# A change to a kernel

A Trainium2 kernel in raw Bass for eight cores. Each change is traced through the code before it is run; then its result is given, and at the end why.

## The inputs

The reference program's inputs, by name, type and shape, before any split over the cores:

~~~text
L0_attn_x: float32 [4, 4096, 2048]
L0_attn_Wq: float32 [2048, 2048]
L0_attn_bq: float32 [2048]
L0_attn_Wk: float32 [2048, 2048]
L0_attn_bk: float32 [2048]
L0_attn_Wv: float32 [2048, 2048]
L0_attn_bv: float32 [2048]
L0_attn_Wo: float32 [2048, 2048]
L0_attn_bo: float32 [2048]
L0_ffn_ln_w: float32 [2048]
L0_ffn_ln_b: float32 [2048]
L0_ffn_W1: float32 [8192, 2048]
L0_ffn_b1: float32 [8192]
L0_ffn_W2: float32 [2048, 8192]
L0_ffn_b2: float32 [2048]
~~~

## The kernel

This version passes the check below. Parts that the changes do not touch are left out, as marked.

~~~python
import math
import numpy as np
import concourse.bass as bass
import concourse.mybir as mybir
F32 = mybir.dt.float32
BF16 = mybir.dt.bfloat16
I32 = mybir.dt.int32
I16 = mybir.dt.int16
I8 = mybir.dt.int8
AF = mybir.ActivationFunctionType
ALU = mybir.AluOpType
AX = mybir.AxisListType
B, S, E, H, D = 4, 4096, 2048, 16, 128
F1 = 8192
T = 2048
KT = E // 128
INVSQ = 1.0 / math.sqrt(D)
EPS = 1e-5
QCLAMP = 2.0 ** -40
EXPMASK = 0x7F800000
INVBASE = 254 << 23
EXPMASK16 = 0x7F80
INVBASE16 = 254 << 7
MAGIC = 12582912.0
RSQ_SEED = 0x5F3759DF
SQ_SEED = 0x1FBD1DF5
GUARD = 1.06
UNITS = ([("V", 0, 0), ("V", 1, 0), ("K", 0, 0), ("Q", 0, 0), ("V", 2, 0), ("K", 1, 0), ("Q", 1, 0),
          ("K", 2, 0), ("Q", 2, 0), ("K", 3, 0), ("Q", 3, 0), ("V", 3, 0)]
         + [("V", 0, 1), ("K", 0, 1), ("K", 1, 1), ("V", 1, 1), ("K", 2, 1), ("K", 3, 1), ("V", 2, 1), ("V", 3, 1)])
PERIODS = [(u, b) for b in range(4) for u in (0, 1)]
for _u in range(2, len(UNITS)):
    PERIODS += [(_u, b) for b in (range(4) if UNITS[_u][2] == 0 else range(4, 8))]
NP_ = len(PERIODS)
NE = 4 * NP_
USLOT = [0, 1, 2] + [k % 2 for k in range(len(UNITS) - 3)]
UUSE = [sum(1 for w in range(u) if USLOT[w] == USLOT[u]) for u in range(len(UNITS))]
ULAST = [max(p for p in range(NP_) if PERIODS[p][0] == u) for u in range(len(UNITS))]
NQ = 128
def period_of(kind, g, b):
    u = UNITS.index((kind, g, 0 if b < 4 else 1))
    return PERIODS.index((u, b))
def pe_order():
    tiles = {}
    for p, (u, b) in enumerate(PERIODS):
        if u == 0:
            tiles[("before", p)] = range(4 * b, 4 * b + 4)
        if u == 4:
            tiles[("after", p)] = [16 + 2 * b, 17 + 2 * b]
        if u == 11:
            tiles[("after", p)] = [24 + 2 * b, 25 + 2 * b]
    due = None
    for p, (u, b) in enumerate(PERIODS):
        for i in tiles.get(("before", p), ()):
            yield ("T", i)
        for s in range(4):
            yield ("E", 4 * p + s)
            if s == 1 and due is not None:
                yield ("N", due)
                due = None
        if UNITS[u][0] != "V":
            due = p
        for i in tiles.get(("after", p), ()):
            yield ("T", i)
ORDER = list(pe_order())
QAFTER = {}
def _spread():
    slack, done = 0.0, 0
    first = 4 * ULAST[2] + 3
    for n, (what, i) in enumerate(ORDER):
        if what == "E":
            slack += 3.5 - (0.0 if UNITS[PERIODS[i // 4][0]][0] == "V" else 2.4)
            if i < first:
                slack = 0.0
        elif what == "T":
            slack -= 5.0
        elif what == "N":
            slack -= 0.7
        if slack >= 9.3:
            QAFTER[n] = 1
            done += 1
            slack -= 9.3
    return done
QA = _spread()
NC_, ND_ = 14, (9, 5, 4)
NB_ = NQ - QA - NC_ - sum(ND_)
QB = QA + NB_
assert QB % 2 == 0 and QB >= 64
VW = 130
XSLOT = [i % 4 if i < 16 else i % 2 for i in range(32)]
XUSE = [sum(1 for w in range(i) if XSLOT[w] == XSLOT[i]) for i in range(32)]
XPREV = [max([w for w in range(i) if XSLOT[w] == XSLOT[i]], default=None) for i in range(32)]
LASTQ = max(u for u in range(12) if UNITS[u][0] != "V")
def b_chunk(gq):
    return (gq + 1) * NB_ // 64 > gq * NB_ // 64
F1_ORDER = [("F1", 0, 0), ("F1", 0, 1), ("F1", 1, 0), ("F2", 0), ("F1", 1, 1), ("F1", 2, 0), ("F2", 1),
            ("F1", 2, 1), ("F1", 3, 0), ("F2", 2), ("F1", 3, 1), ("F2", 3)]
HALVES = [x[1:] for x in F1_ORDER if x[0] == "F1"]
# ... lines 99 to 101 left out
GSLOT = {(0, 0): 0, (0, 1): 1, (1, 0): 2, (1, 1): 0, (2, 0): 1, (2, 1): 2, (3, 0): 0, (3, 1): 1}
def build():
    nc = bass.Bass("TRN2", target_bir_lowering=False)
    sems = {}
    def sem(name):
        if name not in sems:
            sems[name] = nc.alloc_semaphore(name)
        return sems[name]
    def din(name, shape, dtype=F32):
        return nc.dram_tensor(name, shape, dtype, kind="ExternalInput").ap()
# ... lines 112 to 130 left out
    outT = nc.dram_tensor("outT", [KT, 128, T], F32, kind="ExternalOutput").ap()
    def dtmp(name, shape, dtype):
        return nc.dram_tensor(name, shape, dtype, kind="Internal").ap()
    k_t = dtmp("k_t", [H, 128, S], BF16)
    q_t = dtmp("q_t", [H, 128, T], BF16)
    v_h = dtmp("v_h", [H, 128, 32 * VW], BF16)
    xn_h = dtmp("xn_h", [T, E], BF16)
    xnT_h = dtmp("xnT_h", [KT, 128, T], BF16)
    xlq_h = dtmp("xlq_h", [T, E], BF16)
    w1q = dtmp("w1q", [64, 128, KT * 128], BF16)
# ... lines 141 to 145 left out
    def const(name, shape, dtype):
        size = int(np.prod(shape[1:])) * (2 if dtype in (BF16, I16) else 4)
        t = nc.alloc_sbuf_tensor_at(name, shape, dtype, offset=top[0])
        top[0] += (size + 31) // 32 * 32
        return t
    ident = const("ident", [128, 128], BF16)
    ones = const("ones", [128, 128], BF16)
    bq_s = const("bq_s", [128, H], F32)
    bk_s = const("bk_s", [128, H], F32)
# ... lines 155 to 158 left out
    boe = const("boe", [128, KT], F32)
# ... lines 160 to 168 left out
    pam = const("pam", [128, 128], BF16)
# ... lines 170 to 172 left out
    KB = 1024
    def at(name, shape, dtype, kb):
        return nc.alloc_sbuf_tensor_at(name, shape, dtype, offset=R0 + int(kb * KB))
    xnt = at("xnt", [128, 6, KT, 512], BF16, 0)
# ... lines 177 to 182 left out
    xnb = at("xnb", [128, 2, E], BF16, 168)
    stage = at("stage", [128, 2, 4, 4 * VW], BF16, 176)
    sq = at("sq", [128, 4, 512], BF16, 184.125)
# ... lines 186 to 202 left out
    lnb = at("lnb", [128, E], F32, 196)
    qout2 = at("qout2", [128, 32, 128], BF16, 152)
    xtt = at("xtt", [128, 4, 512], F32, 168)
    acs = at("acs", [128, 2, 512], F32, 176)
    gsl = [at(f"g_{i}", [128, 32, 512], BF16, 32 * i) for i in range(3)]
    xlt = [at("xlt_a", [128, KT, 512], BF16, 96), at("xlt_b", [128, KT, 512], BF16, 168)]
    w1t = at("w1t", [128, 6, KT, 128], BF16, 112)
    w2t = at("w2t", [128, 4, 32, 128], BF16, 136)
    g1 = at("g1", [128, 2, 2, 512], BF16, 184)
    xft = at("xft", [128, 2, 512], BF16, 188)
# ... lines 213 to 216 left out
    psum = nc.alloc_psum_tensor("psum", [128, 8, 512], F32)
    def bk(i):
        return psum[:, i, :]
    def av_part(s):
        return psum[:, 4 + 2 * s:6 + 2 * s, 0:2 * VW].rearrange("p b (j c) -> p b j c", c=VW)
    def at_part(s):
        return psum[:, 4 + 2 * s:6 + 2 * s, 384:512].bitcast(BF16)
    def tp_half(n):
        return psum[:, 5 + n % 2, :].bitcast(BF16)
    def v_evict_count(e):
        a = sum(1 for x in range(e + 1) if UNITS[PERIODS[x // 4][0]][0] == "V")
        return a, e + 1 - a
    EV = [v_evict_count(e) for e in range(NE)]
    def is_v(e):
        return UNITS[PERIODS[e // 4][0]][0] == "V"
    def wait_evicted(eng, e):
        if is_v(e):
            eng.wait_ge(sem("s_vev"), EV[e][0])
        else:
            eng.wait_ge(sem("v_rope"), EV[e][1])
    def wait_stored(eng, p):
        eng.wait_ge(sem(f"st_done{p % 2}"), 16 * (p // 2 + 1))
    NORMS = [i for what, i in ORDER if what == "N"]
    NCOL = {}
    for p in range(NP_):
        kind, g, _ = UNITS[PERIODS[p][0]]
# ... lines 243 to 246 left out
    def bcast_mid(a2d, n, m):
        return bass.AP(a2d.tensor, a2d.offset, [a2d.ap[0], [0, n], [1, m]])
    def bcast_in(a2d, n, m):
        return bass.AP(a2d.tensor, a2d.offset, [a2d.ap[0], [1, n], [0, m]])
    def chunk_src(c):
        src = w1h if c < 64 else w2h
        c = c % 64
        return src[c // 2, :, (c % 2) * 2048:(c % 2 + 1) * 2048]
    NQK = sum(1 for e in range(NE) if not is_v(e))
    with nc.Block() as blk:
        @blk.gpsimd
        def _(g):
            g.memset(ones[:], 1.0).then_inc(sem("g_ones"), 1)
            g.dma_start(ident[:], eye).then_inc(sem("c_id"), 16)
            def load_unit(u):
                kind, grp, _ = UNITS[u]
                src = {"V": wv_u, "K": wk_u, "Q": wq_u}[kind]
                s = USLOT[u]
                for k4 in range(4):
                    g.dma_start(wsl[s][:, 4 * k4:4 * k4 + 4, :],
                                src[grp, :, k4 * 2048:(k4 + 1) * 2048]).then_inc(sem(f"w_ld{s}"), 16)
            load_unit(0)
            for dst, src, name in ((bq_s, bqT, "c_bq"), (bk_s, bkT, "c_bk"), (bv_s, bvT, "c_bv"),
                                   (bo_s, boT, "c_bo"), (b1_s, b1T, "c_b1"), (b2_s, b2T, "c_b2")):
                g.dma_start(dst[:], src).then_inc(sem(name), 16)
            g.wait_ge(sem("s_xn"), 2)
            load_unit(1)
            g.wait_ge(sem("s_xn"), 6)
            load_unit(2)
            g.dma_start(cosb[:], cosT[:, 0:T]).then_inc(sem("c_cos"), 16)
            g.dma_start(ssb[:], ssT[:, 0:T]).then_inc(sem("c_ss"), 16)
            def rope_sum(e, nr):
                p = e // 4
                g.wait_ge(sem("v_rope"), nr + 1)
                if e % 4 == 0 and p >= 2:
                    wait_stored(g, p - 2)
                g.tensor_tensor(stage[:, p % 2, e % 4, 0:512], t1[:, nr % 2, :], t2[:, nr % 2, :],
                                ALU.add).then_inc(sem("v_st"), 1)
            after = {}
            for u in range(3, len(UNITS)):
# ... lines 287 to 294 left out
                    g.wait_ge(sem("t_e"), e + 1)
# ... lines 296 to 305 left out
                    g.wait_ge(sem("s_sq"), NQK)
                    g.dma_start(nall[:].rearrange("p a b -> p (a b)"), nsrc).then_inc(sem("nm_ld"), 16)
            def load_wo(wu):
                for k4 in range(4):
                    g.dma_start(wos[wu % 2][:, 4 * k4:4 * k4 + 4, :],
                                wo_u[wu, :, k4 * 2048:(k4 + 1) * 2048]).then_inc(sem(f"wo_ld{wu % 2}"), 16)
            g.wait_ge(sem("t_e"), NE)
# ... lines 313 to 315 left out
            def load_q(c):
                if c >= NQ:
                    return
                g.dma_start(qin[:, c % 2, :], chunk_src(c)).then_inc(sem(f"q_ldp{c % 2}"), 16)
            def after_q(c):
                g.wait_ge(sem("v_q"), c + 1)
                if c % 2 == 1:
                    et, gg = divmod(c // 2 - 32, 2)
                    g.dma_start(w2q[et, :, gg * 4096:(gg + 1) * 4096],
                                qout2[:].rearrange("p a b -> p (a b)")).then_inc(sem("q_st2"), 16)
                load_q(c + 2)
# ... lines 327 to 335 left out
            for r in range(64 + 1):
                if r < 64:
                    tb, et = r // 16, r % 16
                    tok = slice(tb * 512, (tb + 1) * 512)
                    if r == 0:
                        for p in range(2):
                            g.wait_ge(sem(f"ac_st{p}"), 16 * 32)
                        g.wait_ge(sem("xnt_st"), 16 * 4)
                    if r >= 2:
                        g.wait_ge(sem("v_out"), r - 1)
                    g.dma_start(xft[:, r % 2, :], xnT_h[et, :, tok]).then_inc(sem(f"xf_ld{r % 2}"), 16)
                    g.dma_start(acl[:, r % 2, :], acc_h[et, :, tok]).then_inc(sem(f"ac_ld{r % 2}"), 16)
                if r >= 1:
                    q = r - 1
# ... lines 350 to 355 left out
        def _(sy):
            def load_x(i):
                if XPREV[i] is not None:
                    sy.wait_ge(sem("s_xn"), XPREV[i] + 1)
                sy.dma_start(xb[XSLOT[i]][:], xs[i * 128:(i + 1) * 128, :]).then_inc(sem(f"x_ld{XSLOT[i]}"), 16)
            def load_q(c):
                if c >= QB + 2:
                    return
                if c < 2:
                    sy.wait_ge(sem("t_e"), 4 * ULAST[2] + 4)
                sy.dma_start(qin[:, c % 2, :], chunk_src(c)).then_inc(sem(f"q_ld{c % 2}"), 16)
            def after_q(c):
                sy.wait_ge(sem("v_q"), c + 1)
                if c % 2 == 1:
                    if c < 64:
                        pair = c // 2
                        for s in range(2):
                            dst = w1q[2 * pair + s].rearrange("(a b) x -> b a x", a=2)
                            src = qout[64 * s:64 * s + 64].rearrange("b (a x) o -> b a (x o)", a=2)
                            sy.dma_start(dst, src).then_inc(sem("q_st"), 16)
                    else:
                        et, gg = divmod(c // 2 - 32, 2)
                        sy.dma_start(w2q[et, :, gg * 4096:(gg + 1) * 4096],
                                     qout[:].rearrange("p a b -> p (a b)")).then_inc(sem("q_st"), 32)
                load_q(c + 2)
# ... lines 381 to 394 left out
            def load_head0():
                sy.wait_ge(sem("s_tp"), 64)
                sy.wait_ge(sem("xn_st0"), 16 * 8)
                sy.wait_ge(sem("xn_st1"), 16 * 8)
                load_head(0)
            for i in range(4):
                load_x(i)
            c = 0
            for n, (what, i) in enumerate(ORDER):
                if what == "T" and i + 4 < 16:
                    load_x(i + 4)
                elif what == "T" and 14 <= i and i + 2 < 32:
                    load_x(i + 2)
# ... lines 408 to 410 left out
                for _ in range(QAFTER.get(n, 0)):
                    after_q(c)
                    c += 1
                if what == "E" and i == 4 * ULAST[17] + 3:
                    load_head0()
            sy.wait_ge(sem("t_e"), NE)
            load_head(1)
            for par in range(2):
                sy.wait_ge(sem(f"st_done{par}"), 16 * (NP_ // 2))
            sy.wait_ge(sem("v_st"), NQK)
            sy.wait_ge(sem("s_sq"), NQK)
            sy.wait_ge(sem("v_cn"), 1)
            def load_p(m):
                if m >= 2:
                    sy.wait_ge(sem("v_prep"), m - 1)
                sy.dma_start(xp[:, m % 2, :], xn_h[m * 128:(m + 1) * 128, :]).then_inc(sem(f"p_ld{m % 2}"), 16)
            load_p(0)
            load_p(1)
            sy.dma_start(lnw[:], lnw_t).then_inc(sem("c_lnw"), 16)
            sy.dma_start(lnb[:], lnb_t).then_inc(sem("c_lnb"), 16)
            for gq in range(64):
# ... lines 432 to 436 left out
                if gq % 4 == 3:
                    m = gq // 4
                    sy.wait_ge(sem("v_prep"), m + 1)
                    sy.dma_start(xlq_h[m * 128:(m + 1) * 128, :], xq[:]).then_inc(sem("xlq_st"), 16)
                    if m + 2 < 16:
                        load_p(m + 2)
            assert c == QB
            def load_xlt(tb):
                if tb == 1:
                    sy.wait_ge(sem("v_c"), 64)
                    sy.wait_ge(sem("ac_st0"), 16 * 32)
                    sy.wait_ge(sem("ac_st1"), 16 * 32)
                if tb >= 2:
                    sy.wait_ge(sem("t_f"), 64 * (tb - 1))
                for kt in range(KT):
                    sy.dma_start(xlt[tb % 2][:, kt, :],
                                 xlq_h[tb * 512:(tb + 1) * 512, kt * 128:(kt + 1) * 128],
                                 transpose=True).then_inc(sem(f"xl_ld{tb % 2}"), 16)
            def load_w1(f):
                t_, a = HALVES[f // 32]
                ot = a * 32 + f % 32
                if f >= 6:
                    sy.wait_ge(sem("t_f"), f - 5)
                sy.dma_start(w1t[:, f % 6].rearrange("p a b -> p (a b)"),
                             w1q[ot]).then_inc(sem(f"w1_ld{f % 6}"), 16)
            def load_w2(m):
                r, a = F2_SEQ[m]
                et = r % 16
                if m >= 4:
                    sy.wait_ge(sem("t_w2"), m - 3)
                sy.dma_start(w2t[:, m % 4].rearrange("p a b -> p (a b)"),
                             w2q[et, :, a * 4096:(a + 1) * 4096]).then_inc(sem(f"w2_ld{m % 4}"), 16)
            def load_xt(n):
                wu, tb, e4 = n // 16, (n // 4) % 4, n % 4
                if n >= 4:
                    sy.wait_ge(sem("v_c"), n - 3)
                sy.dma_start(xtt[:, n % 4, :],
                             xT[wu * 4 + e4, :, tb * 512:(tb + 1) * 512]).then_inc(sem(f"xt_ld{n % 4}"), 16)
            sy.wait_ge(sem("t_p"), 1024)
            sy.wait_ge(sem("v_av"), 64)
            for n in range(4):
                load_xt(n)
            sy.wait_ge(sem("xlq_st"), 16 * 16)
            load_xlt(0)
            sy.wait_ge(sem("q_st"), 32 * (QB // 2))
            for f in range(6):
                load_w1(f)
            for n in range(4, 64):
                load_xt(n)
            load_xlt(1)
            f = m = 0
            for step in F1_ORDER:
                if step[0] == "F1":
                    for _ in range(32):
                        if f >= 6:
                            load_w1(f)
                        f += 1
                else:
                    if step[1] == 0:
                        sy.wait_ge(sem("q_st2"), 16 * ((NQ - QB) // 2))
                    if step[1] + 2 < 4:
                        load_xlt(step[1] + 2)
                    for _ in range(32):
                        load_w2(m)
                        m += 1
        @blk.tensor
        def _(t):
            t.wait_ge(sem("c_id"), 16)
            t.wait_ge(sem("g_ones"), 1)
            ntp = 0
            for what, i in ORDER:
                if what == "T":
                    t.wait_ge(sem("s_xn"), i + 1)
                    for hf in range(2):
                        if ntp >= 2:
                            t.wait_ge(sem("s_tp"), ntp - 1)
                        dst = tp_half(ntp)
                        for k in range(8):
# ... lines 515 to 520 left out
                    t.wait_ge(sem("s_sq"), 4 * (k + 1))
# ... lines 522 to 532 left out
                    t.wait_ge(sem("s_tp"), 2 * (4 * b + 4))
# ... lines 534 to 543 left out
                    mm.then_inc(sem("t_e"), 1)
            for e in range(NE - 5, NE):
                wait_evicted(t, e)
            def back(gq):
                t.wait_ge(sem("v_an"), gq + 1)
                for j in range(4):
                    mm = t.transpose(at_part(gq % 2)[:, j // 2, (j % 2) * 128:(j % 2 + 1) * 128],
                                     an[:, gq % 2, j, :], ident[:])
                mm.then_inc(sem("t_at"), 1)
# ... lines 553 to 584 left out
            def bias_part(wu):
                if wu == 0:
                    t.wait_ge(sem("c_bv"), 16)
                if wu < 2:
                    t.wait_ge(sem("v_av"), 64)
                else:
                    t.wait_ge(sem("v_boe"), wu - 1)
                for e4 in range(4):
                    for kt in range(KT):
                        mm = t.matmul(psum[:, 6 + wu % 2, e4:e4 + 1], wos[wu % 2][:, kt, e4 * 128:(e4 + 1) * 128],
                                      bv_s[:, kt:kt + 1], start=(kt == 0), stop=(kt == KT - 1))
                mm.then_inc(sem("t_bv"), 1)
# ... lines 597 to 621 left out
            RING = [6, 7, 4, 5, 0, 1, 2, 3]
            ev = []
            f = m = 0
            def wait_bank(n):
                if n < 2:
                    t.wait_ge(sem("v_boe"), 3 + n)
                elif n < 8:
                    t.wait_ge(sem("v_c"), 59 + n - 2)
                else:
                    kind, k = ev[n - 8]
                    t.wait_ge(sem("s_e1" if kind == "F1" else "s_e2"), k + 1)
            for step in F1_ORDER:
                if step[0] == "F1":
                    tb = step[1]
                    t.wait_ge(sem(f"xl_ld{tb % 2}"), 256 * (tb // 2 + 1))
                    for _ in range(32):
                        n = len(ev)
                        wait_bank(n)
                        t.wait_ge(sem(f"w1_ld{f % 6}"), 16 * (f // 6 + 1))
                        for kt in range(KT):
                            mm = t.matmul(bk(RING[n % 8]), w1t[:, f % 6, kt, :], xlt[tb % 2][:, kt, :],
                                          start=(kt == 0), stop=(kt == KT - 1))
                        mm.then_inc(sem("t_f"), 1)
                        ev.append(("F1", f))
                        f += 1
                else:
                    tb = step[1]
                    first = len(ev)
                    for r, a in F2_PARTS[tb]:
# ... lines 651 to 656 left out
                        for k in range(32):
                            mm = t.matmul(bk(RING[n % 8]), w2t[:, m % 4, k, :], gsl[GSLOT[(tb, a)]][:, k, :],
                                          start=(a == 0 and k == 0), stop=(a == 1 and k == 31))
                        mm.then_inc(sem("t_w2"), 1)
                        m += 1
        @blk.scalar
        def _(sc):
            def normalize(i):
                sc.wait_ge(sem("v_ln"), i + 1)
                if i >= 2:
                    sc.wait_ge(sem("t_tp"), 2 * (i - 1))
                    if i - 2 < 16:
                        sc.wait_ge(sem(f"xn_st{i % 2}"), 16 * ((i - 2) // 2 + 1))
                sc.activation(xnb[:, i % 2, :], xb[XSLOT[i]][:], AF.Identity,
                              bias=stt[:, i % 2, 7:8], scale=stt[:, i % 2, 4:5]).then_inc(sem("s_xn"), 1)
                if i < 16:
                    sc.wait_ge(sem("s_xn"), i + 1)
                    sc.dma_start(xn_h[i * 128:(i + 1) * 128, :], xnb[:, i % 2, :]).then_inc(sem(f"xn_st{i % 2}"), 16)
            def square(e, k):
                sc.wait_ge(sem("v_st"), k + 1)
                if k % 4 == 0 and k >= 4:
                    sc.wait_ge(sem("t_n"), k // 4)
                p = e // 4
                sc.activation(sq[:, k % 4, :], stage[:, p % 2, e % 4, 0:512], AF.Square).then_inc(sem("s_sq"), 1)
                if e % 4 == 3:
                    kind, grp, _ = UNITS[PERIODS[p][0]]
                    b = PERIODS[p][1]
                    dst = (k_t if kind == "K" else q_t)[4 * grp:4 * grp + 4, :, b * 512:(b + 1) * 512]
                    sc.dma_start(dst.rearrange("h d t -> d h t"),
                                 stage[:, p % 2, :, 0:512]).then_inc(sem(f"st_done{p % 2}"), 16)
            normalize(0)
            normalize(1)
            ntp = nv = nk = non = 0
            late = []
            for what, i in ORDER:
                if what == "T":
                    b = i // 4
                    for hf in range(2):
                        sc.wait_ge(sem("t_tp"), ntp + 1)
                        if b >= 6 and i % 4 == 0 and hf == 0:
                            last = max(p for p in range(NP_) if PERIODS[p][1] == b - 6)
                            sc.wait_ge(sem("t_e"), 4 * last + 4)
                            if b - 6 < 4:
                                sc.wait_ge(sem("xnt_st"), 16 * (b - 5))
                        sc.activation(xnt[:, b % 6, 8 * hf:8 * hf + 8, (i % 4) * 128:(i % 4 + 1) * 128],
                                      tp_half(ntp).rearrange("p (a c) -> p a c", c=128),
                                      AF.Copy).then_inc(sem("s_tp"), 1)
                        ntp += 1
                    if i % 4 == 3 and b < 4:
                        sc.wait_ge(sem("s_tp"), ntp)
                        if b >= 1:
                            sc.wait_ge(sem("xnt_st"), 16 * b)
                        sc.dma_start(xnT_h[:, :, b * 512:(b + 1) * 512].rearrange("a p t -> p a t"),
                                     xnt[:, b, :, :]).then_inc(sem("xnt_st"), 16)
                    if i + 2 < 32:
                        normalize(i + 2)
                elif what == "E":
                    e = i
                    if late:
                        square(late.pop(), nk)
                        nk += 1
                    if is_v(e):
                        p = e // 4
                        sc.wait_ge(sem("t_e"), e + 1)
                        if e % 4 == 0 and p >= 2:
                            wait_stored(sc, p - 2)
# ... lines 723 to 734 left out
                        if e % 4 == 3:
# ... lines 736 to 738 left out
                            sc.dma_start(v_h[4 * grp:4 * grp + 4, :, b * 4 * VW:(b + 1) * 4 * VW].rearrange("h p x -> p h x"),
                                         stage[:, p % 2]).then_inc(sem(f"st_done{p % 2}"), 16)
                    else:
                        late.append(e)
            assert not late
            sc.wait_ge(sem("v_cn"), 1)
            for gp in range(1024):
                h = gp // 64
# ... lines 747 to 749 left out
                sc.activation(pt[:, gp % 6, :], psum[:, 2 * (gp % 2):2 * (gp % 2) + 2, :].rearrange("p a b -> p (a b)"),
                              AF.Exp, bias=cneg[:, h:h + 1], scale=INVSQ).then_inc(sem("s_p"), 1)
            for n in range(64):
                wu, tb, e4 = n // 16, (n // 4) % 4, n % 4
                sc.wait_ge(sem("v_c"), n + 1)
                sc.dma_start(acc_h[wu * 4 + e4, :, tb * 512:(tb + 1) * 512],
                             acs[:, n % 2, :]).then_inc(sem(f"ac_st{n % 2}"), 16)
            RING = [6, 7, 4, 5, 0, 1, 2, 3]
            sc.wait_ge(sem("c_b1"), 16)
            sc.wait_ge(sem("c_b2"), 16)
            n = f = r = 0
            for step in F1_ORDER:
                if step[0] == "F1":
# ... lines 763 to 766 left out
                    for j in range(32):
                        pr = (f // 2) % 2
                        sc.wait_ge(sem("t_f"), f + 1)
                        ot = half[1] * 32 + j
                        sc.activation(g1[:, pr, f % 2, :], bk(RING[n % 8]), AF.Identity,
                                      bias=b1_s[:, ot:ot + 1]).then_inc(sem("s_e1"), 1)
                        f += 1
                        n += 1
                        if j % 2 == 1:
                            if j == 1 and before:
                                sc.wait_ge(sem("t_w2"), 32 * (before[-1][0] + 1))
                            sc.wait_ge(sem("s_e1"), f)
                            sc.activation(gs[:, j - 1:j + 1, :].rearrange("p a t -> p (a t)"),
                                          g1[:, pr].rearrange("p a t -> p (a t)"),
                                          AF.Gelu_apprx_tanh).then_inc(sem("s_g"), 1)
                else:
                    for et in range(16):
# ... lines 784 to 786 left out
                        sc.activation(h2[:, r % 2, :], bk(RING[n % 8]), AF.Identity,
                                      bias=b2_s[:, et:et + 1]).then_inc(sem("s_e2"), 1)
                        r += 1
                        n += 1
        @blk.vector
        def _(v):
            own = [0]
            def mark(ins):
                ins.then_inc(sem("v_own"), 1)
                own[0] += 1
            def mine():
                v.wait_ge(sem("v_own"), own[0])
# ... lines 799 to 814 left out
            def stats(x, k):
                for j in range(4):
                    ins = v.bn_stats(bst[:, k, j, :], x[:, j * 512:(j + 1) * 512])
                mark(ins)
                mine()
                mark(v.bn_aggr(stt[:, k, 0:2], bst[:, k].rearrange("p a b -> p (a b)")))
                mine()
                rstd(stt[:, k], stt[:, k, 1:2])
            def layernorm(i):
                k = i % 2
                v.wait_ge(sem(f"x_ld{XSLOT[i]}"), 16 * (XUSE[i] + 1))
                if i >= 2:
                    v.wait_ge(sem("s_xn"), i - 1)
                stats(xb[XSLOT[i]], k)
                v.scalar_tensor_tensor(stt[:, k, 7:8], stt[:, k, 0:1], -1.0, stt[:, k, 4:5],
                                       ALU.mult, ALU.mult).then_inc(sem("v_ln"), 1)
            def quant(c):
                k = c % 2
                x = qin[:, k, :]
                x3 = x.rearrange("p (j o) -> p j o", o=64)
                if c < QB + 2:
                    v.wait_ge(sem(f"q_ld{k}"), 16 * (c // 2 + 1))
                else:
                    v.wait_ge(sem(f"q_ldp{k}"), 16 * ((c - QB - 2) // 2 + 1))
                mark(v.tensor_reduce(qam[:], x.rearrange("p (j o) -> p o j", o=64), AX.X, ALU.max,
                                     apply_absolute_value=True))
                mine()
                mark(v.tensor_single_scalar(qsc[:].bitcast(I32), qam[:].bitcast(I32), EXPMASK, ALU.bitwise_and))
                mine()
                mark(v.tensor_scalar(qsc[:], qsc[:], QCLAMP, 2.0 ** -6, ALU.max, ALU.mult))
                mine()
                mark(v.tensor_scalar(qiv[:].bitcast(I32), qsc[:].bitcast(I32), -1, INVBASE, ALU.mult, ALU.add))
                mine()
                x8 = qin[:, k, 0:512].bitcast(I8).rearrange("p (j o) -> p j o", o=64)
                mark(v.tensor_tensor(x8, x3, bcast_mid(qiv[:], 32, 64), ALU.mult))
                mine()
                if c < QB:
                    dst = qout
                    if k == 0 and c >= 2:
                        v.wait_ge(sem("q_st"), 32 * (c // 2))
                else:
                    dst = qout2
                    if k == 0 and c >= QB + 2:
                        v.wait_ge(sem("q_st2"), 16 * ((c - QB) // 2))
                v.tensor_tensor(dst[:, :, k * 64:(k + 1) * 64], x8, bcast_mid(qsc[:], 32, 64),
                                ALU.mult).then_inc(sem("v_q"), 1)
            def rope_products(e, nr):
# ... lines 862 to 865 left out
                cols = slice(b * 512, (b + 1) * 512)
                bias = bk_s if kind == "K" else bq_s
                ps = bk(e % 5)
                v.wait_ge(sem("t_e"), e + 1)
                if nr % 2 == 0 and nr == 0:
                    for name in ("c_bq", "c_bk"):
                        v.wait_ge(sem(name), 16)
                half = 1 if PERIODS[p][1] >= 4 else 0
                v.wait_ge(sem("c_cos"), 16 * (half + 1))
                v.wait_ge(sem("c_ss"), 16 * (half + 1))
                k = nr % 2
                if nr >= 2:
                    v.wait_ge(sem("v_st"), nr - 1)
                v.scalar_tensor_tensor(t1[:, k, :], ps, bias[:, h:h + 1], cosb[:, cols], ALU.add, ALU.mult)
                v.scalar_tensor_tensor(t2[0:64, k, :], psum[64:128, e % 5, :], bias[64:128, h:h + 1],
# ... lines 881 to 958 left out
                        v.wait_ge(sem("xlq_st"), 16 * m)
                    v.tensor_tensor(xq[:].rearrange("p (j b) -> p j b", b=64), hb3,
                                    bcast_mid(psc[:, 0:64], 32, 64), ALU.mult).then_inc(sem("v_prep"), 1)
            def normalize(gq):
                s = gq % 2
                v.wait_ge(sem("t_p"), 16 * (gq + 1))
                got = av_part(s)
                r4 = rec[:, s, :].rearrange("p (b j) -> p b j", b=2)
                mark(v.reciprocal(r4, got[:, :, :, D]))
                mine()
                if gq >= 2:
                    v.wait_ge(sem("t_at"), gq - 1)
                rb = bass.AP(r4.tensor, r4.offset, [r4.ap[0], [2, 2], [1, 2], [0, D]])
                v.tensor_tensor(an[:, s].rearrange("p (b j) d -> p b j d", b=2), got[:, :, :, 0:D], rb,
                                ALU.mult).then_inc(sem("v_an"), 1)
            def keep(gq):
                h, qb = gq // 4, gq % 4
                v.wait_ge(sem("t_at"), gq + 1)
                v.tensor_copy(av[:, h, qb * 512:(qb + 1) * 512].rearrange("p (b q) -> p b q", b=2),
                              at_part(gq % 2)).then_inc(sem("v_av"), 1)
# ... lines 979 to 989 left out
            for n in range(64):
# ... lines 991 to 996 left out
                    v.wait_ge(sem("v_boe"), wu + 1)
                v.wait_ge(sem("t_c"), n + 1)
                v.wait_ge(sem(f"xt_ld{n % 4}"), 16 * (n // 4 + 1))
                if n >= 2:
                    v.wait_ge(sem(f"ac_st{n % 2}"), 16 * (n // 2))
                v.scalar_tensor_tensor(acs[:, n % 2, :], bk(n % 6), boe[:, et:et + 1], xtt[:, n % 4, :],
                                       ALU.add, ALU.add).then_inc(sem("v_c"), 1)
                if n % 4 == 3 and n // 4 < NC_:
                    quant(c)
                    c += 1
            def gquant(hidx, quarter):
                x = gsl[GSLOT[HALVES[hidx]]][:, :, quarter * 128:(quarter + 1) * 128]
                if quarter == 0:
                    v.wait_ge(sem("s_g"), 16 * (hidx + 1))
                mark(v.tensor_reduce(pam[:], x.rearrange("p j t -> p t j"), AX.X, ALU.max,
                                     apply_absolute_value=True))
                mine()
                mark(v.tensor_single_scalar(psc[:].bitcast(I16), pam[:].bitcast(I16), EXPMASK16, ALU.bitwise_and))
                mine()
# ... lines 1016 to 1026 left out
            def epilogue(r):
                v.wait_ge(sem("s_e2"), r + 1)
                v.wait_ge(sem(f"xf_ld{r % 2}"), 16 * (r // 2 + 1))
                if r >= 1:
                    v.wait_ge(sem("v_out"), r)
                mark(v.tensor_tensor(fo[:], xft[:, r % 2, :], h2[:, r % 2, :], ALU.add))
                mine()
                v.wait_ge(sem(f"ac_ld{r % 2}"), 16 * (r // 2 + 1))
                if r >= 2:
                    v.wait_ge(sem(f"o_st{r % 2}"), 16 * (r // 2))
                v.tensor_tensor(ob[:, r % 2, :], fo[:], acl[:, r % 2, :], ALU.add).then_inc(sem("v_out"), 1)
# ... lines 1038 to 1059 left out
PERM = np.arange(E).reshape(64, 2, 16).transpose(2, 1, 0).reshape(-1)
_ROPE_BASE = 10000.0
def _rope_tables():
    inv_freq = 1.0 / _ROPE_BASE ** (np.arange(0, D, 2, dtype=np.float32) / D)
    pos = np.arange(S, dtype=np.float32)
    freqs = np.outer(pos, inv_freq)
    emb = np.concatenate([freqs, freqs], axis=-1)
    cos = np.cos(emb).astype(np.float32)
    sin = np.sin(emb).astype(np.float32)
    ss = np.concatenate([sin[:, :64], -sin[:, 64:]], axis=1)
    return cos, ss
def _units(w):
    return np.ascontiguousarray(w.T.reshape(KT, 128, 4, 512).transpose(2, 1, 0, 3).reshape(4, 128, KT * 512))
def _cols(b):
    return np.ascontiguousarray(b.reshape(-1, 128).T)
def _stage(inputs, core, shared, cos, ss):
    b, h = core // 2, core % 2
    x = inputs["L0_attn_x"]
    perm = np.concatenate([np.arange(h * T, (h + 1) * T), np.arange((1 - h) * T, (2 - h) * T)])
    d = dict(shared)
    d["xs"] = np.ascontiguousarray(x[b][perm][:, PERM])
    d["xT"] = np.ascontiguousarray(x[b, h * T:(h + 1) * T][:, PERM].T.reshape(KT, 128, T))
    d["cosT"] = np.ascontiguousarray(cos[perm].T)
    d["ssT"] = np.ascontiguousarray(ss[perm].T)
    return d
# ... lines 1085 to 1118 left out
~~~

## The check

Each version is built for the chip and then run in the instruction-level simulator with its race detector on. The run must end, and the outputs must be finite and agree with the reference within bounds. A version can fail by a data race, a semaphore race, a deadlock, NaN or inf, wrong values, a read of memory that it has not written, or a refusal by the build. The simulator fills memory that was never written with NaN and refuses most reads of bytes that still belong to an earlier tile.

## Change 1, to the kernel above

~~~diff
--- before.py
+++ after.py
@@ -41,27 +41,26 @@
     u = UNITS.index((kind, g, 0 if b < 4 else 1))
     return PERIODS.index((u, b))
 def pe_order():
-    tiles = {}
+    first = [[p for p, (u, b) in enumerate(PERIODS) if u == w] for w in range(len(UNITS))]
+    slots = []
+    for b in range(3):
+        slots += [(first[u][b], s) for u in (0, 1) for s in (1, 3)]
+    slots += [(p, s) for p in first[4] for s in (1, 3)]
+    slots += [(first[11][0], 3)] + [(p, s) for p in first[11][1:] + first[12][:1] for s in (1, 3)][:7]
+    tiles = {x: 4 + k for k, x in enumerate(slots)}
+    due = None
+    for i in range(4):
+        yield ("T", i)
     for p, (u, b) in enumerate(PERIODS):
-        if u == 0:
-            tiles[("before", p)] = range(4 * b, 4 * b + 4)
-        if u == 4:
-            tiles[("after", p)] = [16 + 2 * b, 17 + 2 * b]
-        if u == 11:
-            tiles[("after", p)] = [24 + 2 * b, 25 + 2 * b]
-    due = None
-    for p, (u, b) in enumerate(PERIODS):
-        for i in tiles.get(("before", p), ()):
-            yield ("T", i)
         for s in range(4):
             yield ("E", 4 * p + s)
             if s == 1 and due is not None:
                 yield ("N", due)
                 due = None
+            if (p, s) in tiles:
+                yield ("T", tiles[p, s])
         if UNITS[u][0] != "V":
             due = p
-        for i in tiles.get(("after", p), ()):
-            yield ("T", i)
 ORDER = list(pe_order())
 QAFTER = {}
 def _spread():
@@ -82,7 +81,7 @@
             slack -= 9.3
     return done
 QA = _spread()
-NC_, ND_ = 14, (9, 5, 4)
+NC_, ND_ = 16, (8, 5, 3)
 NB_ = NQ - QA - NC_ - sum(ND_)
 QB = QA + NB_
 assert QB % 2 == 0 and QB >= 64
@@ -203,10 +202,11 @@
     lnb = at("lnb", [128, E], F32, 196)
     qout2 = at("qout2", [128, 32, 128], BF16, 152)
     xtt = at("xtt", [128, 4, 512], F32, 168)
-    acs = at("acs", [128, 2, 512], F32, 176)
+    acs = at("acs", [128, 8, 512], F32, 80)
     gsl = [at(f"g_{i}", [128, 32, 512], BF16, 32 * i) for i in range(3)]
     xlt = [at("xlt_a", [128, KT, 512], BF16, 96), at("xlt_b", [128, KT, 512], BF16, 168)]
-    w1t = at("w1t", [128, 6, KT, 128], BF16, 112)
+    gtmp = at("gtmp", [128, 32, 128], BF16, 112)
+    w1t = at("w1t", [128, 4, KT, 128], BF16, 120)
     w2t = at("w2t", [128, 4, 32, 128], BF16, 136)
     g1 = at("g1", [128, 2, 2, 512], BF16, 184)
     xft = at("xft", [128, 2, 512], BF16, 188)
@@ -269,9 +269,9 @@
             for dst, src, name in ((bq_s, bqT, "c_bq"), (bk_s, bkT, "c_bk"), (bv_s, bvT, "c_bv"),
                                    (bo_s, boT, "c_bo"), (b1_s, b1T, "c_b1"), (b2_s, b2T, "c_b2")):
                 g.dma_start(dst[:], src).then_inc(sem(name), 16)
-            g.wait_ge(sem("s_xn"), 2)
+            g.wait_ge(sem("s_xn"), 1)
             load_unit(1)
-            g.wait_ge(sem("s_xn"), 6)
+            g.wait_ge(sem("s_xn"), 8)
             load_unit(2)
             g.dma_start(cosb[:], cosT[:, 0:T]).then_inc(sem("c_cos"), 16)
             g.dma_start(ssb[:], ssT[:, 0:T]).then_inc(sem("c_ss"), 16)
@@ -338,8 +338,8 @@
                     tb, et = r // 16, r % 16
                     tok = slice(tb * 512, (tb + 1) * 512)
                     if r == 0:
-                        for p in range(2):
-                            g.wait_ge(sem(f"ac_st{p}"), 16 * 32)
+                        for p in range(8):
+                            g.wait_ge(sem(f"ac_st{p}"), 16 * 8)
                         g.wait_ge(sem("xnt_st"), 16 * 4)
                     if r >= 2:
                         g.wait_ge(sem("v_out"), r - 1)
@@ -401,6 +401,9 @@
                 load_x(i)
             c = 0
             for n, (what, i) in enumerate(ORDER):
+                if what == "T" and i < 16:
+                    sy.wait_ge(sem("s_xn"), i + 1)
+                    sy.dma_start(xn_h[i * 128:(i + 1) * 128, :], xnb[:, i % 2, :]).then_inc(sem(f"xn_st{i % 2}"), 16)
                 if what == "T" and i + 4 < 16:
                     load_x(i + 4)
                 elif what == "T" and 14 <= i and i + 2 < 32:
@@ -411,6 +414,11 @@
                 for _ in range(QAFTER.get(n, 0)):
                     after_q(c)
                     c += 1
+                for b in range(4):
+                    if what == "E" and i == 4 * ULAST[5 + b] + 3:
+                        sy.wait_ge(sem("s_tp"), 8 * (b + 1))
+                        sy.dma_start(xnT_h[:, :, b * 512:(b + 1) * 512].rearrange("a p t -> p a t"),
+                                     xnt[:, b, :, :]).then_inc(sem("xnt_st"), 16)
                 if what == "E" and i == 4 * ULAST[17] + 3:
                     load_head0()
             sy.wait_ge(sem("t_e"), NE)
@@ -441,24 +449,21 @@
                     if m + 2 < 16:
                         load_p(m + 2)
             assert c == QB
-            def load_xlt(tb):
-                if tb == 1:
+            def load_xlt(tb, kt):
+                if kt == 0 and tb == 1:
                     sy.wait_ge(sem("v_c"), 64)
-                    sy.wait_ge(sem("ac_st0"), 16 * 32)
-                    sy.wait_ge(sem("ac_st1"), 16 * 32)
-                if tb >= 2:
+                elif kt == 0 and tb >= 2:
                     sy.wait_ge(sem("t_f"), 64 * (tb - 1))
-                for kt in range(KT):
-                    sy.dma_start(xlt[tb % 2][:, kt, :],
-                                 xlq_h[tb * 512:(tb + 1) * 512, kt * 128:(kt + 1) * 128],
-                                 transpose=True).then_inc(sem(f"xl_ld{tb % 2}"), 16)
+                sy.dma_start(xlt[tb % 2][:, kt, :],
+                             xlq_h[tb * 512:(tb + 1) * 512, kt * 128:(kt + 1) * 128],
+                             transpose=True).then_inc(sem(f"xl_ld{tb % 2}"), 16)
             def load_w1(f):
                 t_, a = HALVES[f // 32]
                 ot = a * 32 + f % 32
-                if f >= 6:
-                    sy.wait_ge(sem("t_f"), f - 5)
-                sy.dma_start(w1t[:, f % 6].rearrange("p a b -> p (a b)"),
-                             w1q[ot]).then_inc(sem(f"w1_ld{f % 6}"), 16)
+                if f >= 4:
+                    sy.wait_ge(sem("t_f"), f - 3)
+                sy.dma_start(w1t[:, f % 4].rearrange("p a b -> p (a b)"),
+                             w1q[ot]).then_inc(sem(f"w1_ld{f % 4}"), 16)
             def load_w2(m):
                 r, a = F2_SEQ[m]
                 et = r % 16
@@ -474,31 +479,33 @@
                              xT[wu * 4 + e4, :, tb * 512:(tb + 1) * 512]).then_inc(sem(f"xt_ld{n % 4}"), 16)
             sy.wait_ge(sem("t_p"), 1024)
             sy.wait_ge(sem("v_av"), 64)
-            for n in range(4):
+            for n in range(64):
                 load_xt(n)
-            sy.wait_ge(sem("xlq_st"), 16 * 16)
-            load_xlt(0)
-            sy.wait_ge(sem("q_st"), 32 * (QB // 2))
-            for f in range(6):
-                load_w1(f)
-            for n in range(4, 64):
-                load_xt(n)
-            load_xlt(1)
+                if n == 8:
+                    sy.wait_ge(sem("xlq_st"), 16 * 16)
+                if 8 <= n < 40 and n % 2 == 0:
+                    load_xlt(0, (n - 8) // 2)
+                if n == 40:
+                    sy.wait_ge(sem("q_st"), 32 * (QB // 2))
+                if 40 <= n < 44:
+                    load_w1(n - 40)
             f = m = 0
             for step in F1_ORDER:
                 if step[0] == "F1":
-                    for _ in range(32):
-                        if f >= 6:
+                    for k in range(32):
+                        if f >= 4:
                             load_w1(f)
                         f += 1
+                        if step == ("F1", 0, 1) and k % 2 == 1:
+                            load_xlt(1, k // 2)
                 else:
                     if step[1] == 0:
                         sy.wait_ge(sem("q_st2"), 16 * ((NQ - QB) // 2))
-                    if step[1] + 2 < 4:
-                        load_xlt(step[1] + 2)
-                    for _ in range(32):
+                    for k in range(32):
                         load_w2(m)
                         m += 1
+                        if k % 2 == 1 and step[1] + 2 < 4:
+                            load_xlt(step[1] + 2, k // 2)
         @blk.tensor
         def _(t):
             t.wait_ge(sem("c_id"), 16)
@@ -637,9 +644,9 @@
                     for _ in range(32):
                         n = len(ev)
                         wait_bank(n)
-                        t.wait_ge(sem(f"w1_ld{f % 6}"), 16 * (f // 6 + 1))
+                        t.wait_ge(sem(f"w1_ld{f % 4}"), 16 * (f // 4 + 1))
                         for kt in range(KT):
-                            mm = t.matmul(bk(RING[n % 8]), w1t[:, f % 6, kt, :], xlt[tb % 2][:, kt, :],
+                            mm = t.matmul(bk(RING[n % 8]), w1t[:, f % 4, kt, :], xlt[tb % 2][:, kt, :],
                                           start=(kt == 0), stop=(kt == KT - 1))
                         mm.then_inc(sem("t_f"), 1)
                         ev.append(("F1", f))
@@ -669,25 +676,27 @@
                         sc.wait_ge(sem(f"xn_st{i % 2}"), 16 * ((i - 2) // 2 + 1))
                 sc.activation(xnb[:, i % 2, :], xb[XSLOT[i]][:], AF.Identity,
                               bias=stt[:, i % 2, 7:8], scale=stt[:, i % 2, 4:5]).then_inc(sem("s_xn"), 1)
-                if i < 16:
-                    sc.wait_ge(sem("s_xn"), i + 1)
-                    sc.dma_start(xn_h[i * 128:(i + 1) * 128, :], xnb[:, i % 2, :]).then_inc(sem(f"xn_st{i % 2}"), 16)
             def square(e, k):
-                sc.wait_ge(sem("v_st"), k + 1)
+                if k == 0:
+                    sc.wait_ge(sem("c_bq"), 16)
+                    sc.wait_ge(sem("c_bk"), 16)
+                sc.wait_ge(sem("t_e"), e + 1)
                 if k % 4 == 0 and k >= 4:
                     sc.wait_ge(sem("t_n"), k // 4)
-                p = e // 4
-                sc.activation(sq[:, k % 4, :], stage[:, p % 2, e % 4, 0:512], AF.Square).then_inc(sem("s_sq"), 1)
-                if e % 4 == 3:
-                    kind, grp, _ = UNITS[PERIODS[p][0]]
-                    b = PERIODS[p][1]
-                    dst = (k_t if kind == "K" else q_t)[4 * grp:4 * grp + 4, :, b * 512:(b + 1) * 512]
-                    sc.dma_start(dst.rearrange("h d t -> d h t"),
-                                 stage[:, p % 2, :, 0:512]).then_inc(sem(f"st_done{p % 2}"), 16)
+                kind, grp, _ = UNITS[PERIODS[e // 4][0]]
+                h = 4 * grp + e % 4
+                sc.activation(sq[:, k % 4, :], bk(e % 5), AF.Square,
+                              bias=(bk_s if kind == "K" else bq_s)[:, h:h + 1]).then_inc(sem("s_sq"), 1)
+            def store_kq(p):
+                kind, grp, _ = UNITS[PERIODS[p][0]]
+                b = PERIODS[p][1]
+                sc.wait_ge(sem("v_st"), EV[4 * p + 3][1])
+                dst = (k_t if kind == "K" else q_t)[4 * grp:4 * grp + 4, :, b * 512:(b + 1) * 512]
+                sc.dma_start(dst.rearrange("h d t -> d h t"),
+                             stage[:, p % 2, :, 0:512]).then_inc(sem(f"st_done{p % 2}"), 16)
             normalize(0)
-            normalize(1)
             ntp = nv = nk = non = 0
-            late = []
+            held = None
             for what, i in ORDER:
                 if what == "T":
                     b = i // 4
@@ -696,25 +705,15 @@
                         if b >= 6 and i % 4 == 0 and hf == 0:
                             last = max(p for p in range(NP_) if PERIODS[p][1] == b - 6)
                             sc.wait_ge(sem("t_e"), 4 * last + 4)
-                            if b - 6 < 4:
-                                sc.wait_ge(sem("xnt_st"), 16 * (b - 5))
+                            sc.wait_ge(sem("xnt_st"), 16 * (b - 5))
                         sc.activation(xnt[:, b % 6, 8 * hf:8 * hf + 8, (i % 4) * 128:(i % 4 + 1) * 128],
                                       tp_half(ntp).rearrange("p (a c) -> p a c", c=128),
                                       AF.Copy).then_inc(sem("s_tp"), 1)
                         ntp += 1
-                    if i % 4 == 3 and b < 4:
-                        sc.wait_ge(sem("s_tp"), ntp)
-                        if b >= 1:
-                            sc.wait_ge(sem("xnt_st"), 16 * b)
-                        sc.dma_start(xnT_h[:, :, b * 512:(b + 1) * 512].rearrange("a p t -> p a t"),
-                                     xnt[:, b, :, :]).then_inc(sem("xnt_st"), 16)
-                    if i + 2 < 32:
-                        normalize(i + 2)
+                    if i + 1 < 32:
+                        normalize(i + 1)
                 elif what == "E":
                     e = i
-                    if late:
-                        square(late.pop(), nk)
-                        nk += 1
                     if is_v(e):
                         p = e // 4
                         sc.wait_ge(sem("t_e"), e + 1)
@@ -739,8 +738,14 @@
                             sc.dma_start(v_h[4 * grp:4 * grp + 4, :, b * 4 * VW:(b + 1) * 4 * VW].rearrange("h p x -> p h x"),
                                          stage[:, p % 2]).then_inc(sem(f"st_done{p % 2}"), 16)
                     else:
-                        late.append(e)
-            assert not late
+                        square(e, nk)
+                        nk += 1
+                    if e % 4 == 2 and held is not None:
+                        store_kq(held)
+                        held = None
+                    if e % 4 == 3 and not is_v(e):
+                        held = e // 4
+            assert held is None
             sc.wait_ge(sem("v_cn"), 1)
             for gp in range(1024):
                 h = gp // 64
@@ -753,7 +758,7 @@
                 wu, tb, e4 = n // 16, (n // 4) % 4, n % 4
                 sc.wait_ge(sem("v_c"), n + 1)
                 sc.dma_start(acc_h[wu * 4 + e4, :, tb * 512:(tb + 1) * 512],
-                             acs[:, n % 2, :]).then_inc(sem(f"ac_st{n % 2}"), 16)
+                             acs[:, n % 8, :]).then_inc(sem(f"ac_st{n % 8}"), 16)
             RING = [6, 7, 4, 5, 0, 1, 2, 3]
             sc.wait_ge(sem("c_b1"), 16)
             sc.wait_ge(sem("c_b2"), 16)
@@ -773,6 +778,9 @@
                         f += 1
                         n += 1
                         if j % 2 == 1:
+                            if j == 1 and hidx == 2:
+                                for par in range(8):
+                                    sc.wait_ge(sem(f"ac_st{par}"), 16 * 8)
                             if j == 1 and before:
                                 sc.wait_ge(sem("t_w2"), 32 * (before[-1][0] + 1))
                             sc.wait_ge(sem("s_e1"), f)
@@ -866,7 +874,7 @@
                 cols = slice(b * 512, (b + 1) * 512)
                 bias = bk_s if kind == "K" else bq_s
                 ps = bk(e % 5)
-                v.wait_ge(sem("t_e"), e + 1)
+                v.wait_ge(sem("s_sq"), nr + 1)
                 if nr % 2 == 0 and nr == 0:
                     for name in ("c_bq", "c_bk"):
                         v.wait_ge(sem(name), 16)
@@ -997,9 +1005,9 @@
                     v.wait_ge(sem("v_boe"), wu + 1)
                 v.wait_ge(sem("t_c"), n + 1)
                 v.wait_ge(sem(f"xt_ld{n % 4}"), 16 * (n // 4 + 1))
-                if n >= 2:
-                    v.wait_ge(sem(f"ac_st{n % 2}"), 16 * (n // 2))
-                v.scalar_tensor_tensor(acs[:, n % 2, :], bk(n % 6), boe[:, et:et + 1], xtt[:, n % 4, :],
+                if n >= 8:
+                    v.wait_ge(sem(f"ac_st{n % 8}"), 16 * (n // 8))
+                v.scalar_tensor_tensor(acs[:, n % 8, :], bk(n % 6), boe[:, et:et + 1], xtt[:, n % 4, :],
                                        ALU.add, ALU.add).then_inc(sem("v_c"), 1)
                 if n % 4 == 3 and n // 4 < NC_:
                     quant(c)
@@ -1008,8 +1016,12 @@
                 x = gsl[GSLOT[HALVES[hidx]]][:, :, quarter * 128:(quarter + 1) * 128]
                 if quarter == 0:
                     v.wait_ge(sem("s_g"), 16 * (hidx + 1))
-                mark(v.tensor_reduce(pam[:], x.rearrange("p j t -> p t j"), AX.X, ALU.max,
-                                     apply_absolute_value=True))
+                mark(v.tensor_single_scalar(gtmp[:].bitcast(I16), x.bitcast(I16), 0x7FFF, ALU.bitwise_and))
+                for half in (16, 8, 4, 2):
+                    mine()
+                    mark(v.tensor_tensor(gtmp[:, 0:half, :], gtmp[:, 0:half, :], gtmp[:, half:2 * half, :], ALU.max))
+                mine()
+                mark(v.tensor_tensor(pam[:], gtmp[:, 0, :], gtmp[:, 1, :], ALU.max))
                 mine()
                 mark(v.tensor_single_scalar(psc[:].bitcast(I16), pam[:].bitcast(I16), EXPMASK16, ALU.bitwise_and))
                 mine()
~~~

### Trace

1. The diff, hunk by hunk.
- `pe_order`: `tiles` becomes a map from (period, s) to one tile; tiles 0 to 3 come first and the rest follow single E steps.
- `NC_, ND_`: 14, (9,5,4) becomes 16, (8,5,3).
- `acs`: 2 slots at 176 KiB become 8 slots at 80 KiB; semaphores `ac_st0..7`.
- `gtmp` is new at 112 KiB; `w1t` goes to 4 slots at 120 KiB; `w1_ld{f % 4}`.
- gpsimd: the `s_xn` thresholds become 1 and 8; its `ac_st` wait covers 8 parities.
- sync: it takes over the `xn_h` stores (`xn_st`) and the `xnT_h` stores (`xnt_st`); `load_xlt` is split per `kt` and interleaved.
- tensor: `w1t` is indexed mod 4.
- scalar: `square` reads PSUM bank `e % 5` with a bias; `store_kq` is held until the next period; `normalize` runs one tile ahead; the inline stores are removed; an `ac_st` wait is added at `hidx == 2`.
- vector: rope waits on `s_sq`; `acs` mod 8; `gquant` takes its maximum by a tree in `gtmp`.

2. Tile order. The slots number 12 + 8 + 1 + 7 = 28, so tiles 4..31 are each placed once. Unit 0 block 1 needs tiles 4..7, placed in block 0 of units 0 and 1. Tile 24 follows E s=3 of unit 11 block 0; tile 28 follows s=3 of unit 11 block 2; tile 31 follows s=1 of unit 12's first period. Unit 12's third and fourth periods need 24..27 and 28..31. All are there in time.

3. Quant counts. Before `first`, `slack` is reset to zero, and after it the same sixteen T, E and N costs are summed in another order, with no T near the end, so `QA` stays. 14 + 18 = 32 = 16 + 16, so `NB_` and the parity of `QB` hold. `n // 4 < 16` gives 16 quants.

4. The `xn_h` store. sync waits `s_xn >= i + 1`, then stores `xnb[i % 2]`. `normalize(2)` waits `xn_st0 >= 16`, and `normalize(16)` waits `xn_st0 >= 128`. Each store on one parity is issued only after an `s_xn` increment that itself followed the wait on the store two tiles back. One DMA per semaphore is in flight, so this is ordered.
Could sync and scalar block each other? Scalar runs `normalize(0)` before the loop and `normalize(i + 1)` after T i, so `s_xn >= i + 1` is due before sync needs it at T i. No cycle.

5. The `xnT_h` store. Before, scalar had `sc.wait_ge(sem("xnt_st"), 16 * b)` ahead of store b, so store b-1 had landed before the next was issued. The new code, on sync at the ends of units 5, 6, 7 and 8, is `sy.wait_ge(sem("s_tp"), 8 * (b + 1))` and then the DMA with `.then_inc(sem("xnt_st"), 16)`.
The data are present: `s_tp` is 8, 16, 24, 32 for b = 0..3. What orders store 1 after the completion of store 0? Between them sync's printed waits are on `v_q` and `s_tp`; neither of these follows from `xnt_st`. The only other printed waits on `xnt_st` are scalar's at b = 6 and 7, in unit 11, and gpsimd's total of 64 much later.

6. The consumers. At tile 24 (b = 6) scalar waits `t_e >= 4 * last + 4` and `xnt_st >= 16 * (b - 5)` = 16, then overwrites `xnt[:, 0]`, which store 0 reads. At tile 28 it waits for 32 and overwrites `xnt[:, 1]`.
By then all four stores may have been issued, a possible 64. The first 16 can be a mixture of store 0's and store 1's increments. The DMA page of the Trainium skill says that two DMAs in flight on one semaphore can fill the count before the earlier has landed, and that completion on an issuing engine is not FIFO; it asks for one semaphore per in-flight slot. So the count of 16 alone does not identify store 0, nor the count of 32 stores 0 and 1. The passage of several units makes early completion likely in time, but time alone is not an ordering. Likely this is a wait that different increments can meet, with an unordered overwrite of `xnt` as its consequence.

7. `square` from PSUM. Scalar waits `t_e >= e + 1` and reads bank `e % 5`; vector waits `s_sq >= nr + 1` before reading the same bank; the tensor engine's printed helper `wait_evicted` uses `v_rope`, which now follows both readers. No collision. The biases are covered by `c_bq` and `c_bk` at k = 0. Rotation keeps the sum of squares, so the norm keeps its meaning.
Does `t_n` deadlock? Square k = 4 waits for the norm of period p, which the tensor engine issues after E s=1 of period p+1. That norm needs the four squares of p, already done, so it proceeds.

8. `store_kq`. It runs at s=2 of the next period and waits `v_st >= EV[4p+3][1]`. Stage slot p % 2 is reused in period p+2, whose `wait_stored` finds the store already issued in p+1. No cycle is visible; `rope_products` is partly left out.

9. `acs`. Vector at n = 8 waits `ac_st0 >= 16`, and at n = 63 `ac_st7 >= 112`. The store totals are 8 per parity, matching 16 * 8. `acs` spans 80 to 96 KiB, inside `gsl[2]`, first written for half (1,0), which is index 2; the new scalar wait precedes it. Other tenants of 80 to 96 KiB, `xnt` apart, are in left-out allocation lines.

10. FFN buffers. `gtmp` is 32*128*2 = 8 KiB, at 112..120; `w1t` is 16 KiB, at 120..136, next to `w2t`. Load f waits `t_f >= f - 3`, so the matmul of f-4 is done. `load_xlt(1, 0)` waits `v_c >= 64`, which frees `xtt`; `load_xlt(2, 0)` waits `t_f >= 64`; `load_xlt(3, 0)` waits 128. Only totals of 256 are awaited on `xl_ld`, so the sixteen DMAs may share it.

11. The tree in `gquant`. Masking by 0x7FFF yields absolute bf16 values; halves 16, 8, 4, 2 and the last pair cover 32 entries. Each step has `mark` and `mine`. The operands are SBUF, start at partition 0, and are 2-byte. The rest of `gquant` is left out.

12. Weighing. The new order, PSUM reads, `acs` ring and tree close where printed. The likeliest fault is at `xnt_st`: dropping the wait between its four stores leaves partial-count waits of 16 and 32 that by their count alone do not name their DMA. It is met at tile 24, before the attention and FFN phases. A missing order would hold on every schedule; a detector that takes same-queue DMAs as finishing in order would let it by. A semaphore race is forecast, with a data race on `xnt` as the next likeliest report.

Verdict before the run: it fails with a semaphore race (chance of passing: 17 in 100).

### Result

The version passed the check. It also gave the right result on a Trainium2 chip.

## Why change 1 passed

A near version failed with a data race:

~~~text
PsumBankConflict: PSUM bank conflict (core 0): DVE READ(psum) and the earlier Activation READ(psum) both use PSUM bank 2, partitions 0-31, and nothing orders them: the earlier instruction is Activation instruction #92 and engine DVE is only synchronized with Activation instructions through #85.
Prior Instruction I-33123 : ACT Activation out=[dt.bfloat16@sq_76_set:[[2048, 128], [1, 512]]] in=[dt.float32@psum_set+1024:[[4096, 128], [1, 512]], dt.float32@bk_s_46_set:[[16, 128], [1, 1]], 1, 0] func=ActivationFunctionType.Square  update:S[s_sq]++1
[cut]
~~~

From that version to this one:

~~~diff
--- before.py
+++ after.py
@@ -235,5 +235,4 @@
         else:
             eng.wait_ge(sem("v_rope"), EV[e][1])
-            eng.wait_ge(sem("s_sq"), EV[e][1])
     def wait_stored(eng, p):
         eng.wait_ge(sem(f"st_done{p % 2}"), 16 * (p // 2 + 1))
@@ -742,5 +741,5 @@
                         square(e, nk)
                         nk += 1
-                    if e % 4 == 1 and held is not None:
+                    if e % 4 == 2 and held is not None:
                         store_kq(held)
                         held = None
@@ -876,5 +875,5 @@
                 bias = bk_s if kind == "K" else bq_s
                 ps = bk(e % 5)
-                v.wait_ge(sem("t_e"), e + 1)
+                v.wait_ge(sem("s_sq"), nr + 1)
                 if nr % 2 == 0 and nr == 0:
                     for name in ("c_bq", "c_bk"):
~~~

The riskiest place is the new `square`. It reads `bk(e % 5)` on the Activation engine, and `rope_products` reads the same bank on the vector engine.

The line that keeps this right is `v.wait_ge(sem("s_sq"), nr + 1)`: the rope read starts only after that eviction's square has completed. The tensor engine's `wait_evicted` may then wait on `v_rope` alone, because `v_rope` follows both readers.

The near version had `v.wait_ge(sem("t_e"), e + 1)` there. Both engines were then released by the same matmul. Its extra `s_sq` wait in `wait_evicted` held back only the tensor engine's reuse of the bank. The message names this pair: DVE READ and Activation READ on bank 2, partitions 0-31, with the Activation instruction being `func=ActivationFunctionType.Square` and updating `s_sq`.

The deciding rule is in the message and in the Trainium skill's PSUM page: two engines on one bank and quadrant collide, reads against reads included. In the kernel before the change, `square` read `stage` in SBUF after `v_st`, so it never touched the bank.

No message says why the four `xnt_st` stores pass.

The trace in hindsight. Step 7 closed the real risk with the right line. Step 12 and the verdict went wrong by forecasting that the check would report `sc.wait_ge(sem("xnt_st"), 16 * (b - 5))` as a semaphore race.

All four stores can be issued before the wait for 16, and the dropped `sc.wait_ge(sem("xnt_st"), 16 * b)` had serialised them. The Trainium skill's DMA page does say that such a count need not name store 0.

What was assumed is that the check would report this. Step 12 itself named a condition under which it would not.

The passing version still has this partial count. One right chip result shows only that it did no harm there. The message concerns a PSUM bank and says nothing of this count.

To carry over. When a change moves an engine's input from SBUF to a PSUM bank that a second engine also reads, check that one reader waits for the other, not merely for the matmul. A partial count shared by same-engine DMAs is a hazard by the DMA page where a counted and an uncounted one can both still be in flight at the wait.
